# A change to a kernel

A Trainium2 kernel in Tile for eight cores. Each change is traced through the code before it is run; then its result is given, and at the end why.

## The inputs

From the reference program:

~~~python
kernel_name = 'mk_xattn_ffn_d2_seqx_r4_72fc23'
~~~

The reference program's inputs, by name, type and shape, before any split over the cores:

~~~text
x: bfloat16 [4, 512, 256]
ctx_1024: bfloat16 [4, 512, 256]
L0_xattn_Wq: bfloat16 [256, 256]
L0_xattn_bq: bfloat16 [256]
L0_xattn_Wk: bfloat16 [256, 256]
L0_xattn_bk: bfloat16 [256]
L0_xattn_Wv: bfloat16 [256, 256]
L0_xattn_bv: bfloat16 [256]
L0_xattn_Wo: bfloat16 [256, 256]
L0_xattn_bo: bfloat16 [256]
L0_ffn_W_up: bfloat16 [1024, 256]
L0_ffn_W_down: bfloat16 [256, 1024]
L0_ffn_W_q: bfloat16 [512, 256]
L0_ffn_keys: bfloat16 [4, 64, 2, 64]
L0_ffn_down_embed: bfloat16 [1024, 256]
L0_ffn_up_embed: bfloat16 [1024, 256]
L1_xattn_Wq: bfloat16 [256, 256]
L1_xattn_Wk: bfloat16 [256, 256]
L1_xattn_Wv: bfloat16 [256, 256]
L1_ffn_ln_gamma: bfloat16 [256]
L1_ffn_ln_beta: bfloat16 [256]
L1_ffn_gate_w: bfloat16 [8, 256]
L1_ffn_w1: bfloat16 [8, 512, 256]
L1_ffn_w2: bfloat16 [8, 256, 512]
~~~

## The kernel

This version passes the check below. Parts that the changes do not touch are left out, as marked.

~~~python
from contextlib import ExitStack
import concourse.bass as bass
from concourse import mybir
from concourse.kernels.custom_comms.mesh import tile_mesh_allgather_device
AF = mybir.ActivationFunctionType
ALU = mybir.AluOpType
AX = mybir.AxisListType
BF = mybir.dt.bfloat16
F32 = mybir.dt.float32
I32 = mybir.dt.int32
F16 = mybir.dt.float16
EPS = 1e-5
WARM = 9
LMIN, LMAX = 1e-15, 1e15
def input_shard_spec():
    return {
        "x": (("core_a", "core_b"), "hbm", None),
# ... lines 18 to 40 stand in the diff
def nosync(tc, later, earlier):
    tc.add_manual_dep(
        later.ins, earlier.ins.name, mybir.DependencyInfo(mybir.DependencyClass.NoSync, mybir.DependencyReason.DATA), reason="engine order"
    )
def load_and_prep(tc, nc, k, ins, st):
    const = st.enter_context(tc.sbuf_pool(name="const", bufs=1))
    k.const = const
    zero = const.tile([128, 512], BF, name="zero")
    nc.vector.memset(zero[:], 0.0)
    hot = k.pss.tile([128, 512], F32, name="hot", tag="s")
    for _ in range(WARM):
        nc.tensor.matmul(hot[:], lhsT=zero[:, 0:128], rhs=zero[:], start=True, stop=True)
    sync, act_q = nc.sync, nc.scalar
    nc.scalar.preload_act_table_set("exp_and_others")
    xb = const.tile([128, 2, 256], BF, name="xb")
    sync.dma_start(out=xb[:], in_=ins["x"][0].rearrange("(t p) d -> p t d", p=128))
    k.x0 = xb
    k.rows = const.tile([1, 3, 256], BF, name="rows")
    def row(i, n):
        act_q.dma_start(out=k.rows[:, i, :], in_=ins["L0_xattn_" + n][None, :])
    def tr(name, src, rows, cols):
        t = const.tile([128, cols // 128, rows], BF, name=name)
        sync.dma_start_transpose(
            out=t[:] if cols > 128 else t[:, 0, :], in_=src if isinstance(src, bass.AP) else src[:, :]
        )
        return t
    k.wqT, k.wkT, k.wvT = [None, None], [None, None], [None, None]
    k.ctxT = tr("ctxT", ins["ctx_1024"][0], 512, 256)
    k.wqT[0] = tr("wqT", ins["L0_xattn_Wq"], 256, 256)
    k.wkT[0] = tr("wkT", ins["L0_xattn_Wk"], 256, 256)
    row(0, "bq")
    k.wvT[0] = tr("wvT", ins["L0_xattn_Wv"], 256, 256)
    row(1, "bv")
    k.keysT = tr("keysT", ins["L0_ffn_keys"].rearrange("h k p n -> (h k) (p n)"), 256, 128)
    k.woT = tr("woT", ins["L0_xattn_Wo"], 256, 256)
    row(2, "bo")
    k.wrT = tr("wrT", ins["L0_ffn_W_q"], 512, 256)
    k.deT = tr("deT", ins["L0_ffn_down_embed"], 1024, 256)
    k.wkT[1] = tr("wkT1", ins["L1_xattn_Wk"], 256, 256)
    k.wvT[1] = tr("wvT1", ins["L1_xattn_Wv"], 256, 256)
    k.wupT = tr("wupT", ins["L0_ffn_W_up"], 1024, 256)
    k.ue = const.tile([128, 8, 256], BF, name="ue")
    sync.dma_start(out=k.ue[:], in_=ins["L0_ffn_up_embed"].rearrange("(a p) d -> p a d", p=128))
    k.wdnT = tr("wdnT", ins["L0_ffn_W_down"], 256, 1024)
    k.gate = const.tile([8, 256], BF, name="gate")
    sync.dma_start(out=k.gate[:], in_=ins["L1_ffn_gate_w"][:, :])
    k.gam = const.tile([128, 2], BF, name="gam")
    k.bet = const.tile([128, 2], BF, name="bet")
    with nc.allow_non_contiguous_dma(reason="small columns"):
        sync.dma_start(out=k.gam[:], in_=ins["L1_ffn_ln_gamma"].rearrange("(a p) -> p a", p=128))
        sync.dma_start(out=k.bet[:], in_=ins["L1_ffn_ln_beta"].rearrange("(a p) -> p a", p=128))
    k.wqT[1] = tr("wqT1", ins["L1_xattn_Wq"], 256, 256)
    k.w1T = tr("w1T", ins["L1_ffn_w1"].rearrange("e f c -> (e f) c"), 4096, 256)
    k.w2T = tr("w2T", ins["L1_ffn_w2"].rearrange("e c f -> (e c) f"), 2048, 512)
    ident = const.tile([128, 128], BF, name="ident")
    nc.gpsimd.memset(ident[:], 1.0)
    di = k.work.tile([128, 4, 256], F32, name="di", tag="di", bufs=1)
    nc.gpsimd.affine_select(
# ... lines 99 to 106 stand in the diff
    nc.vector.memset(k.ecol[:], 2.718281828459045)
    hmask = const.tile([128, 8], F32, name="hmask")
    nc.vector.tensor_reduce(out=hmask[:], in_=ident[:].rearrange("p (j d) -> p j d", j=8), op=ALU.add, axis=AX.X)
    k.heads = const.tile([128, 8, 128], BF, name="heads")
    nc.vector.tensor_copy(k.heads[:], hmask[:, :, None].to_broadcast([128, 8, 128]))
    hc = const.tile([128, 2], F32, name="hc")
    nc.vector.memset(hc[:, 0:1], 0.0)
    nc.vector.memset(hc[:, 1:2], 256.0)
    half = nc.vector.partition_id() % 2
    k.hsel = const.tile([128, 1], F32, name="hsel")
    nc.vector.tensor_copy(k.hsel[:], hc[:, bass.ds(half, 1)])
    nc.gpsimd.iota(di[:], pattern=[[-128, 4], [1, 256]], base=0, channel_multiplier=-1, allow_small_or_imprecise_dtypes=True)
    nc.scalar.activation(di[:], di[:], AF.Abs, bias=k.hsel[:, 0:1])
    k.tw = const.tile([128, 4, 256], BF, name="tw")
    nc.scalar.activation(k.tw[:], di[:], AF.Exp, scale=-0.1)
LAT = {"P": 0.2, "A": 0.15, "V": 0.14, "G": 0.16, "N": 0.2}
SELF = {"P": 0.0, "A": 0.14, "V": 0.12, "G": 0.1, "N": 0.0}
SLACK = 0.2
BIAS = {
    "att0.0A": 8.5, "att0.0P": -4.1, "att0.1A": 1.1, "att0.1P": -1.0, "att0.1V": -1.2, "att1.0A": 3.1, "att1.0P": 0.2,
    "att1.1A": 54.2, "att1.1P": -5.6, "exp.0A": -11.2, "exp.0P": 0.3, "exp.0V": 16.8, "exp.1A": -14.5, "exp.1P": -37.9,
    "exp.1V": 1.9, "flagP": 18.9, "flagV": -7.1, "gate.0G": 15.7, "gate.0P": 74.0, "gate.0V": -14.9, "gate.1G": 3.5,
    "gate.1P": 53.1, "gate.1V": 5.5, "grid.0P": 10.0, "grid.0V": 1.4, "grid.1A": -9.9, "grid.1P": 14.0, "grid.1V": 2.0,
    "gwP": 4.5, "gwV": 8.5, "keysG": -29.7, "kv0A": -8.0, "kv1A": 0.6, "lna0.0G": 1.0, "lna0.0V": -2.9, "lna0.1G": 1.9,
    "lna0.1P": -0.8, "lna0.1V": -32.5, "lna1.0G": 1.8, "lna1.0P": -5.6, "lna1.0V": 43.6, "lna1.1G": -0.2, "lna1.1P": -1.6,
    "lna1.1V": 2.9, "lnf0.0G": -0.4, "lnf0.0P": -6.3, "lnf0.0V": -4.7, "lnf0.1G": 12.7, "lnf0.1V": 47.2, "lnf1.0G": -22.4,
    "lnf1.0P": -1.0, "lnf1.1G": 0.8, "lnf1.1P": 38.8, "lnf1.1V": -0.4, "mlp.0A": 1.3, "mlp.0P": 22.1, "mlp.0V": 11.8,
    "mlp.1A": 3.3, "mlp.1P": -30.4, "mlp.1V": -22.5, "norm0.0V": 8.3, "norm0.1V": -2.1, "norm1.0V": 6.7, "norm1.1V": -9.9,
    "out.0P": 1.7, "out.0V": 1.1, "out.1P": -53.8, "out.1V": 5.8, "q0.0P": 8.0, "q0.0V": 12.4, "q0.1P": 9.6, "q0.1V": 6.9,
    "q1.0P": -6.3, "q1.0V": 23.8, "q1.1P": 14.6, "q1.1V": 16.1, "ret.0A": -2.9, "ret.0G": -19.9, "ret.0P": -14.8,
    "ret.0V": 22.5, "ret.1A": -10.7, "ret.1G": -23.0, "ret.1P": -1.5, "ret.1V": 1.0,
}
SLOTS = {"ps2": 2, "ps1": 4, "p": 4, "pb": 4, "E": 2, "Q": 2, "X": 8, "hT1": 3, "QT": 2, "xh": 2, "qb": 2, "sr": 4}
class Op:
    __slots__ = ("engs", "fn", "deps", "users", "al", "prio", "left", "done", "eng", "keys", "name", "group", "table", "num")
class Plan:
    def __init__(self, arrive):
        self.ops, self.wr, self.rd, self.slot = [], {}, {}, {}
        self.arrive, self.at = arrive, ""
    def op(self, engs, fn, r=(), w=(), al=(), after=(), table=None):
        o = Op()
        o.engs, o.fn, o.al, o.users, o.done = engs, fn, dict(al), [], None
        o.deps = set(after)
        for key in r:
            o.deps.update(self.wr.get(key, ()))
        for key in w:
            if key in o.al:
                continue
            o.deps.update(self.wr.get(key, ()))
            o.deps.update(self.rd.get(key, ()))
        o.keys = [key for key in (*r, *w)]
        o.num = len(self.ops)
        o.name, o.group, o.table = w[0], self.at + min(engs, key=engs.get), table
        for key in r:
            self.rd.setdefault(key, []).append(o)
        for key in w:
            self.wr.setdefault(key, []).append(o)
        for key, pool in o.al.items():
            self.slot[key] = pool
        self.ops.append(o)
        return o
    def order(self, slack):
# ... lines 169 to 176 left out
        for o in reversed(self.ops):
            best = 0.0
            for u in o.users:
                best = max(best, u.prio + 0.15)
            o.prio = best + min(o.engs.values()) + BIAS.get(o.group, 0.0)
        free, table = {"P": 4.6, "A": 2.2, "V": 2.2, "G": 1.8, "N": 0.0}, "exp"
# ... lines 183 to 186 left out
        def slots(o):
            at = 0.0
            for key, pool in o.al.items():
# ... lines 190 to 193 left out
                for kk in held:
                    us = touch[kk]
                    if all(u.done is not None for u in us):
                        ends.append((max(u.done + LAT[u.eng] for u in us), kk))
# ... lines 198 to 203 left out
        while ready:
            cands = []
            for o in ready:
# ... lines 207 to 212 left out
                for e, dur in o.engs.items():
                    s = max(at, free[e])
                    for d in o.deps:
                        s = max(s, d.done + (SELF[e] if d.eng == e else LAT[d.eng]))
                    if e == "A" and o.table and o.table != table:
# ... lines 218 to 226 left out
            for key, pool in o.al.items():
# ... lines 228 to 230 left out
                if len(held) >= SLOTS[pool]:
                    ends = []
                    for kk in held:
                        if all(u.done is not None for u in touch[kk]):
                            ends.append((max(u.done + LAT[u.eng] for u in touch[kk]), kk))
                    held.remove(min(ends)[1])
                held.append(key)
            o.eng, o.done = e, end
            if e == "A" and o.table:
                table = o.table
# ... lines 241 to 248 left out
                if u.left == 0:
                    ready.append(u)
        assert len(out) == len(self.ops)
        return out
    def emit(self, nc):
        if not ORDER:
            for _, o in self.order(SLACK):
                o.fn(o.eng)
            return
        seen, table = set(), "exp"
        for word in ORDER.split():
            o, e = self.ops[int(word[:-1])], word[-1]
            assert e in o.engs and o not in seen and seen.issuperset(o.deps)
            seen.add(o)
            if e == "A" and o.table not in (None, table):
                table = o.table
                nc.scalar.preload_act_table_set(table + "_and_others")
            o.fn(e)
        assert len(seen) == len(self.ops)
class Now:
    def op(self, engs, fn, r=(), w=(), al=(), after=(), table=None):
        fn(min(engs, key=engs.get))
def copy_by(nc, e, out, in_, relu=False):
    if e == "A":
        nc.scalar.activation(out, in_, AF.Relu if relu else AF.Copy)
    elif relu:
        nc.vector.tensor_scalar(out=out, in0=in_, scalar1=0.0, scalar2=None, op0=ALU.max)
    else:
        nc.vector.tensor_copy(out, in_)
def program(nc, k, S, yout, true_max):
    w, C = k.work, k.const
    T = k.T = {}
    ps1 = lambda shape, dt, name: k.psm.tile(shape, dt, name=name, tag="m")
    ps2 = lambda shape, dt, name: k.pss.tile(shape, dt, name=name, tag="s")
    x1, x2, x3 = (w.tile([128, 2, 256], F32, name=n, tag=n, bufs=1) for n in ("x1", "x2", "x3"))
    XS = {"x0": k.x0, "x1": x1, "x2": x2, "x3": x3}
    def layernorm(t, src, tag):
# ... lines 286 to 304 stand in the diff
            for a in range(2):
                nc.tensor.transpose(pt[:, a, :], T["xh" + n][:, a * 128 : (a + 1) * 128], k.ident[:])
# ... lines 307 to 314 stand in the diff
    def queries(layer, t, xt):
        n, S.at = f"{layer}.{t}", f"q{layer}.{t}"
        def project(e):
            qp = T["qp" + n] = ps1([128, 2, 128], F32, "qp")
            xT = T[xt]
            for g in range(2):
                for a in range(2):
                    nc.tensor.matmul(
                        qp[:, g, :],
                        lhsT=k.wqT[layer][:, a, g * 128 : g * 128 + 128],
                        rhs=xT[:, a, :],
                        start=a == 0,
                        stop=a == 1 and layer == 1,
                    )
                if layer == 0:
                    nc.tensor.matmul(
                        qp[:, g, :], lhsT=k.rows[:, 0, g * 128 : g * 128 + 128], rhs=k.ones[:], start=False, stop=True
                    )
        def copy(e):
            qb = T["qb" + n] = w.tile([128, 2, 128], BF, name="qb", tag="qb")
            qp = T["qp" + n]
            if layer == 0:
                nc.vector.tensor_scalar(out=qb[:], in0=qp[:], scalar1=2.5, scalar2=None, op0=ALU.mult)
            else:
                nc.vector.tensor_scalar(out=qb[:], in0=qp[:], scalar1=0.0, scalar2=None, op0=ALU.max)
        def mask(g):
            def f(e):
                if g == 0:
                    T["QT" + n] = w.tile([128, 2, 8, 128], BF, name="QT", tag="QT")
                (nc.gpsimd if e == "G" else nc.vector).tensor_tensor(
                    out=T["QT" + n][:, g],
                    in0=T["qb" + n][:, g, None, :].to_broadcast([128, 8, 128]),
                    in1=k.heads[:],
                    op=ALU.mult,
                )
            return f
        S.op({"P": 0.5 if layer == 0 else 0.3}, project, r=[xt, f"wq{layer}"], w=["qp" + n], al={"qp" + n: "ps1"})
# ... lines 352 to 355 left out
        S.at = f"kv{layer}"
        KT = C.tile([128, 2, 512], BF, name=f"KT{layer}")
        V = C.tile([128, 4, 16, 17], BF, name=f"V{layer}")
# ... lines 359 to 400 left out
    def attention(layer, t):
        n, S.at = f"{layer}.{t}", f"att{layer}.{t}"
        KT, V = k.KT[layer], k.V[layer]
        mT = true_max_rows(nc, k, layer, t, T["QT" + n], KT) if true_max else None
        escale = 0.25 if layer else 0.1
        def unit(i):
# ... lines 407 to 427 left out
            def expo(e):
                p = T["p" + u] = w.tile([128, 8, 128], BF, name="p", tag="p", bufs=4)
                nc.scalar.activation(p[:], T["s" + u][:], AF.Exp, scale=escale)
            def weigh(e):
                pb = T["pb" + u] = w.tile([128, 8, 128], BF, name="pb", tag="pb", bufs=4)
                (nc.gpsimd if e == "G" else nc.vector).tensor_tensor(
# ... lines 434 to 436 left out
                    op=ALU.mult,
# ... lines 438 to 455 left out
            S.op({"A": 0.905}, expo, r=["s" + u], w=["p" + u], al={"p" + u: "p"}, table="exp")
# ... lines 457 to 463 left out
    def normalise(layer, t, dt):
        n, S.at = f"{layer}.{t}", f"norm{layer}.{t}"
        def inv(e):
            nc.vector.reciprocal(k.rall[:, layer, t, :], T["o" + n][:, :, 16])
        def mul(e):
            on = T["on" + n] = w.tile([128, 16, 16], dt, name="on", tag=f"on{layer}")
            rl = k.rall[:, layer, t, :]
            nc.vector.tensor_tensor(
                out=on[:], in0=T["o" + n][:, :, 0:16], in1=rl[:, :, None].to_broadcast([128, 16, 16]), op=ALU.mult
# ... lines 473 to 475 left out
    def project_out(t):
        S.at = f"out.{t}"
# ... lines 478 to 490 left out
        def add(e):
            nc.vector.tensor_tensor(out=x1[:, t, :], in0=k.x0[:, t, :], in1=T[f"yo.{t}"][:], op=ALU.add)
# ... lines 493 to 495 left out
        S.op({"V": 0.34}, add, r=[f"yo.{t}"], w=[f"x1.{t}"])
    def retrieve(t):
        xk, S.at = f"xTf0.{t}", f"ret.{t}"
        D = lambda name: f"{name}.{t}"
# ... lines 500 to 506 left out
                            qp[64 * q : 64 * q + 64, h, :], lhsT=wr[:, a, q, h, :], rhs=T[xk][:, a, :], start=a == 0, stop=a == 1
                        )
        def rcopy(e):
            rq = T[D("rqs")] = w.tile([128, 4, 128], BF, name="rqs", tag="rqs")
            copy_by(nc, e, rq[:], T[D("rq")][:])
        def smul(e):
            sim = T[D("sim")] = ps1([128, 4, 2, 64], F32, "sim")
            for h in range(4):
                nc.tensor.matmul(sim[:, h, :, :], lhsT=T[D("rqs")][:, h, :], rhs=k.kbd[:, h, :], start=True, stop=True)
        def lists(hh):
            def f(e):
                if hh == 0:
                    T[D("xi")] = w.tile([128, 4, 2, 8], F32, name="xi", tag="xi")
                    T[D("yi")] = w.tile([128, 4, 8], F32, name="yi", tag="yi")
                xi, yi, sim = T[D("xi")], T[D("yi")], T[D("sim")]
                for h in (hh, hh + 1):
                    nc.vector.max(xi[:, h, 0, :], sim[:, h, 0, 0:16])
                    nc.vector.max(xi[:, h, 1, :], sim[:, h, 0, 16:64])
                    nc.vector.max(yi[:, h, :], sim[:, h, 1, :])
            return f
        def sums(e):
            al = T[D("al")] = w.tile([128, 4, 2, 20], F32, name="al", tag="al")
            xi, yi = T[D("xi")], T[D("yi")]
            c0 = 0
            for i0, ni, nj in ((0, 1, 8), (1, 1, 4), (2, 1, 2), (3, 1, 2), (4, 4, 1)):
                m = ni * nj
                x = xi[:, :, :, i0 : i0 + ni]
                y = yi[:, :, None, 0:nj]
                nc.vector.tensor_tensor(
                    out=al[:, :, :, c0 : c0 + m],
                    in0=x.to_broadcast([128, 4, 2, m]) if ni == 1 else x,
                    in1=y.to_broadcast([128, 4, 2, m]),
                    op=ALU.add,
                )
                c0 += m
        def best(e):
            al = T[D("al")]
# ... lines 544 to 557 stand in the diff
            for h in range(4):
                nc.vector.max(out8[:, h, :], al[:, h, 1, :])
            te = T[D("te")] = w.tile([128, 2, 4, 8], F32, name="te", tag="te")
            nb = negm[:, :, None].to_broadcast([128, 4, 8])
            nc.vector.tensor_tensor(out=te[:, 0], in0=top[:], in1=nb, op=ALU.add)
            nc.vector.tensor_tensor(out=te[:, 1], in0=out8[:], in1=nb, op=ALU.add)
            m = T[D("msk")] = w.tile([128, 4, 8], F32, name="msk", tag="msk")
            nc.vector.tensor_tensor(out=m[:], in0=out8[:], in1=thr[:, :, None].to_broadcast([128, 4, 8]), op=ALU.is_ge)
        def small(e):
# ... lines 567 to 576 stand in the diff
            nc.gpsimd.tensor_tensor(out=m[:], in0=m[:], in1=T[D("rz")][:, :, None].to_broadcast([128, 4, 8]), op=ALU.mult)
            nc.gpsimd.tensor_scalar(out=m[:], in0=m[:], scalar1=T[D("G1")][:, 511:512], scalar2=None, op0=ALU.mult)
        def gmul(i):
            def f(e):
                gp = T[D(f"gp{i}")] = ps1([128, 512], F32, "gpx")
                for a in range(2):
                    nc.tensor.matmul(
                        gp[:], lhsT=T[xk][:, a, :], rhs=k.deT[:, a, i * 512 : i * 512 + 512], start=a == 0, stop=a == 1
                    )
            return f
        def gcopy(i):
            def f(e):
                if D("G") not in T:
                    T[D("G")] = w.tile([128, 1024], BF, name="G", tag="G")
                copy_by(nc, e, T[D("G")][:, i * 512 : i * 512 + 512], T[D(f"gp{i}")][:])
                T[D(f"G{i}")] = T[D("G")][:, i * 512 : i * 512 + 512]
            return f
        S.op({"P": 0.57}, rmul, r=[xk, "wr"], w=[D("rq")], al={D("rq"): "ps1"})
        S.op({"A": 0.48, "V": 0.6}, rcopy, r=[D("rq")], w=[D("rqs")])
        S.op({"P": 0.27}, smul, r=[D("rqs"), "kbd"], w=[D("sim")], al={D("sim"): "ps1"})
# ... lines 597 to 607 stand in the diff
            S.op({"A": 0.48, "V": 0.6}, gcopy(i), r=[key], w=[D(f"G{i}")])
        S.op({"G": 0.95}, last, r=[D("ee"), D("rz"), D("G1")], w=[D("msk")])
    def grid(t, h):
        n, S.at = f"{t}.{h}", f"grid.{t}"
        def scores(e):
            s = T["sg" + n] = ps2([128, 1024], F32, "sg")
            for i in range(2):
                c = slice(i * 512, i * 512 + 512)
                nc.tensor.matmul(s[:, c], lhsT=T[f"rqs.{t}"][:, h, :], rhs=k.kgrid[:, h, c], start=True, stop=True)
        def expo(e):
            E = T["E" + n] = w.tile([128, 1024], BF, name="E", tag="E")
            nc.scalar.activation(E[:], T["sg" + n][:], AF.Exp, bias=T[f"negm.{t}"][:, h : h + 1])
        def pick(e):
            Q = T["Q" + n] = w.tile([128, 1024], BF, name="Q", tag="Q")
            nc.vector.scalar_tensor_tensor(
                out=Q[:], in0=T["sg" + n][:], scalar=T[f"thr.{t}"][:, h : h + 1], in1=T["E" + n][:], op0=ALU.is_ge, op1=ALU.mult
            )
        def times(e):
            X = T["X" + n] = w.tile([128, 1024], BF, name="X", tag="X", bufs=8)
            (nc.gpsimd if e == "G" else nc.vector).tensor_tensor(
# ... lines 628 to 634 stand in the diff
        S.at = f"exp.{t}"
        def clamped(e):
            wl = w.tile([128, 4, 8], F32, name="wl", tag="wl")
            T[f"wl1.{t}"] = w.tile([128, 1], F32, name="wl1", tag="wl1")
            nc.scalar.activation(wl[:], T[f"msk.{t}"][:], AF.Silu, accum_out=T[f"wl1.{t}"][:])
        S.op({"A": 0.23}, clamped, r=[f"msk.{t}"], w=[f"wl1.{t}"], table="silu")
        for h in range(4):
            n = f"{t}.{h}"
            def act(e, n=n, h=h):
                X = T["X" + n]
                nc.scalar.activation(X[:], X[:], AF.Silu, scale=T[f"rz.{t}"][:, h : h + 1])
            def add(e, n=n):
                X = T["X" + n]
                nc.vector.tensor_tensor(out=X[:, 1023:1024], in0=X[:, 1023:1024], in1=T[f"wl1.{t}"][:], op=ALU.add)
            def flip(e, n=n, h=h):
                if h == 0:
                    T[f"wt.{t}"] = ps2([128, 8, 128], F32, "wt")
                wt, X = T[f"wt.{t}"], T["X" + n]
                for c in range(8):
                    nc.tensor.matmul(
                        wt[:, c, :],
                        lhsT=X[:, c * 128 : c * 128 + 128],
                        rhs=k.ident[:],
                        start=(h == 0 and c % 4 == 0),
                        stop=(h == 3 and c % 4 == 3),
                        skip_group_check=True,
                    )
            S.op({"A": 1.04}, act, r=[f"rz.{t}"], w=["X" + n], table="silu")
            if h == 0:
                S.op({"V": 0.07}, add, r=[f"wl1.{t}"], w=["X" + n])
            S.op({"P": 0.52}, flip, r=["X" + n], w=[f"wt.{t}"], al={f"wt.{t}": "ps2"} if h == 0 else ())
        def up(e):
            ps = T[f"up.{t}"] = ps2([128, 8, 128], F32, "up")
            for c in range(8):
                for a in range(2):
                    nc.tensor.matmul(
                        ps[:, c, :], lhsT=k.wupT[:, a, c * 128 : c * 128 + 128], rhs=T[f"xTf0.{t}"][:, a, :], start=a == 0, stop=a == 1
                    )
        def gate(e):
            hT = T[f"hT.{t}"] = w.tile([128, 8, 128], BF, name="hT", tag="hT")
            nc.scalar.activation(hT[:], T[f"up.{t}"][:], AF.Silu)
        def wcopy(e):
            WT = T[f"WT.{t}"] = w.tile([128, 8, 128], BF, name="WT", tag="WT")
            copy_by(nc, e, WT[:], T[f"wt.{t}"][:])
        def dense(i):
            def f(e):
                if i == 0:
                    T[f"y.{t}"] = ps1([128, 256], F32, "y")
                for c in range(4 * i, 4 * i + 4):
                    nc.tensor.matmul(T[f"y.{t}"][:], lhsT=T[f"hT.{t}"][:, c, :], rhs=k.wdnT[:, c, :], start=c == 0, stop=False)
            return f
        def sparse(i):
            def f(e):
                for c in range(4 * i, 4 * i + 4):
                    nc.tensor.matmul(T[f"y.{t}"][:], lhsT=T[f"WT.{t}"][:, c, :], rhs=k.ue[:, c, :], start=False, stop=c == 7)
            return f
        def add2(e):
            nc.vector.tensor_tensor(out=x2[:, t, :], in0=x1[:, t, :], in1=T[f"y.{t}"][:], op=ALU.add)
        S.op({"P": 1.07}, up, r=[f"xTf0.{t}", "wup"], w=[f"up.{t}"], al={f"up.{t}": "ps2"})
        S.op({"A": 0.905}, gate, r=[f"up.{t}"], w=[f"hT.{t}"], table="silu")
        S.op({"V": 1.13, "A": 0.92}, wcopy, r=[f"wt.{t}"], w=[f"WT.{t}"])
        for i in range(2):
            S.op({"P": 0.53}, dense(i), r=[f"hT.{t}", "wdn"], w=[f"y.{t}"], al=() if i else {f"y.{t}": "ps1"})
        for i in range(2):
            S.op({"P": 0.53}, sparse(i), r=[f"WT.{t}", "ue"], w=[f"y.{t}"])
        S.op({"V": 0.34}, add2, r=[f"y.{t}", f"x1.{t}"], w=[f"x2.{t}"])
# ... lines 701 to 715 stand in the diff
                nc.tensor.matmul(lp[:], lhsT=T["xT" + n][:, a, :], rhs=k.gg[:, a, :], start=a == 0, stop=a == 1)
# ... lines 717 to 746 stand in the diff
            def f(e):
                if i == 0:
                    T[f"mu{t}.{ep}"] = ps2([128, 2, 4, 128], F32, "mu")
                ps, xT = T[f"mu{t}.{ep}"], T[f"xTf1.{t}"]
                for f in range(4):
                    c = (2 * ep + i) * 512 + f * 128
                    for a in range(2):
                        nc.tensor.matmul(ps[:, i, f, :], lhsT=k.w1T[:, a, c : c + 128], rhs=xT[:, a, :], start=a == 0, stop=a == 1)
            return f
        def gelu(ep, ii):
            def f(e):
                if ii[0] == 0:
                    T[f"hT1{t}.{ep}"] = w.tile([128, 2, 4, 128], BF, name="hT1", tag="hT1", bufs=3)
                i = slice(ii[0], ii[-1] + 1)
                nc.scalar.activation(T[f"hT1{t}.{ep}"][:, i], T[f"mu{t}.{ep}"][:, i], AF.Gelu)
            return f
        def down(ep, i):
            def f(e):
                if i == 0:
                    T[f"ye{t}.{ep}"] = ps1([128, 2, 256], F32, "ye")
                ex = 2 * ep + i
                for f in range(4):
                    nc.tensor.matmul(
                        T[f"ye{t}.{ep}"][:, i, :],
                        lhsT=T[f"hT1{t}.{ep}"][:, i, f, :],
                        rhs=k.w2T[:, f, ex * 256 : ex * 256 + 256],
                        start=f == 0,
                        stop=f == 3,
                    )
            return f
        def add(ep, i):
            ex = 2 * ep + i
            def f(e):
                nc.vector.scalar_tensor_tensor(
                    out=yout[t][:, 0:256] if ex == 7 else acc[:],
                    in0=T[f"ye{t}.{ep}"][:, i, :],
                    scalar=T[f"comb.{t}"][:, ex : ex + 1],
                    in1=x3[:, t, :] if ex == 0 else acc[:],
                    op0=ALU.mult,
                    op1=ALU.add,
                )
            return f
        for ep in range(4):
            mu, hT, ye = (f"{x}{t}.{ep}" for x in ("mu", "hT1", "ye"))
            S.op({"P": 0.53}, up(ep, 0), r=[f"xTf1.{t}", "w1"], w=[mu], al={mu: "ps2"})
            S.op({"P": 0.53}, up(ep, 1), r=[f"xTf1.{t}", "w1", mu], w=[mu + "b"])
            if ep < 3:
                S.op({"A": 0.93}, gelu(ep, (0, 1)), r=[mu, mu + "b"], w=[hT, hT + "b"], al={hT: "hT1"}, table="gelu")
            else:
                S.op({"A": 0.48}, gelu(ep, (0,)), r=[mu], w=[hT], al={hT: "hT1"}, table="gelu")
# ... lines 797 to 804 stand in the diff
            layernorm(t, "x0", "a0")
            queries(0, t, f"xTa0.{t}")
    else:
        layernorm(0, "x0", "a0")
        queries(0, 0, "xTa0.0")
        project_kv(0)
        layernorm(1, "x0", "a0")
        queries(0, 1, "xTa0.1")
        prep_keys(nc, k, S)
    for t in range(2):
        attention(0, t)
    if not true_max:
        project_kv(1)
        prep_gate(nc, k, S)
    for t in range(2):
        normalise(0, t, BF)
        project_out(t)
        layernorm(t, "x1", "f0")
        retrieve(t)
        for h in range(4):
            grid(t, h)
    for t in range(2):
        experts(t)
    for t in range(2):
        layernorm(t, "x2", "a1")
        queries(1, t, f"xTa1.{t}")
    for t in range(2):
        attention(1, t)
    for t in range(2):
        def add3(e, t=t):
            on = T[f"on1.{t}"]
            (nc.gpsimd if e == "G" else nc.vector).tensor_tensor(
                out=x3[:, t, :], in0=x2[:, t, :], in1=on[:].rearrange("p h d -> p (h d)"), op=ALU.add
            )
        normalise(1, t, F32)
        S.op({"V": 0.34, "G": 0.6}, add3, r=[f"on1.{t}", f"x2.{t}"], w=[f"x3.{t}"])
        layernorm(t, "x3", "f1")
# ... lines 842 to 844 left out
def prep_keys(nc, k, S):
    const, keysT, S.at = k.const, k.keysT, "keys"
    k.kbd = const.tile([128, 4, 128], BF, name="kbd")
    k.kgrid = const.tile([128, 4, 1024], BF, name="kgrid")
# ... lines 849 to 865 left out
def prep_gate(nc, k, S):
    T, C, S.at = k.T, k.const, "gw"
# ... lines 868 to 870 left out
    k.gb = C.tile([128, 8], F32, name="gb")
# ... lines 872 to 875 left out
    def fold(e):
        nc.vector.tensor_copy(gT[:], T["gp"][:])
        nc.vector.tensor_tensor(out=k.gg[:], in0=gT[:], in1=k.gam[:, :, None].to_broadcast([128, 2, 8]), op=ALU.mult)
# ... lines 879 to 888 left out
    S.op({"V": 0.07}, lambda e: nc.vector.tensor_copy(k.gb[:], T["gbp"][:]), r=["gbp"], w=["gb"])
def true_max_rows(nc, k, layer, t, QT, KT):
    w = k.work
    mx = w.tile([128, 16], F32, name="tmx", tag="tmx")
    for n in range(8):
# ... lines 894 to 899 left out
        nc.vector.tensor_reduce(out=mx[:, 2 * n : 2 * n + 2], in_=s[:], op=ALU.max, axis=AX.X)
    nm = w.tile([128, 8, 16], BF, name="tnm", tag="tnm")
    nc.vector.memset(nm[:, 2:8, :], 0.0)
    nc.vector.tensor_scalar(out=nm[:, 0, :], in0=mx[:], scalar1=-1.0, scalar2=None, op0=ALU.mult)
    lo = w.tile([128, 16], F32, name="tlo", tag="tlo")
    nc.vector.tensor_tensor(out=lo[:], in0=mx[:], in1=nm[:, 0, :], op=ALU.add)
    nc.vector.tensor_scalar(out=nm[:, 1, :], in0=lo[:], scalar1=-1.0, scalar2=None, op0=ALU.mult)
# ... lines 907 to 909 left out
    for h in range(16):
        nc.vector.tensor_scalar(out=mT[:, h, :], in0=pt[:], scalar1=k.sl[:, h : h + 1], scalar2=None, op0=ALU.mult)
    return mT
def prep_true_max(nc, k):
    w = k.work
    k.sl = w.tile([128, 16], F32, name="sl", tag="sl")
    nc.vector.tensor_tensor(out=k.sl[:], in0=k.ident[:, 0:16], in1=k.ident[:, 16:32], op=ALU.add)
# ... lines 917 to 922 left out
    for t in range(2):
        nc.vector.tensor_scalar(
            out=k.B[:, t], in0=di[:, :, t * 128 : t * 128 + 128], scalar1=-1.0, scalar2=None, op0=ALU.mult
# ... lines 926 to 930 left out
    nc.vector.tensor_scalar(out=k.BQ[:], in0=bi[:], scalar1=-1.0, scalar2=None, op0=ALU.mult)
def safe_rows(nc, k, S, out):
    w = k.work
    S.at = "flag"
    def count(e):
# ... lines 936 to 940 left out
        nc.vector.scalar_tensor_tensor(
            out=ok2[:], in0=r, scalar=1.0 / LMIN, in1=ok[:], op0=ALU.is_le, op1=ALU.mult, accum_out=cnt[:]
# ... lines 943 to 945 left out
def unsafe_flag(nc, k, S, safe):
    w, T = k.work, k.T
    flag = k.const.tile([1, 1], I32, name="flag")
# ... lines 949 to 967 left out
def kernel(tc, ins, outs):
    nc = tc.nc
    k = K()
    with ExitStack() as st:
# ... lines 972 to 974 left out
        k.KT, k.V = {}, {}
        with tc.manual_schedule(engines=ENGINES):
            load_and_prep(tc, nc, k, ins, st)
            k.rall = k.const.tile([128, 2, 2, 16], F32, name="rall")
            k.onec = k.const.tile([128, 1], BF, name="onec")
            nc.vector.memset(k.onec[:], 1.0)
            yout = [k.const.tile([128, n], BF, name=f"yout{t}") for t, n in enumerate((258, 256))]
            every = [k.const.tile([128, 8, n], BF, name=f"every{t}") for t, n in enumerate((258, 256))]
# ... lines 983 to 994 left out
            for t in range(2):
                S.op(
                    {"V": 0.07},
                    lambda e, t=t: nc.vector.tensor_copy(every[t][:, 0, 0:1], k.T[f"comb.{t}"][:, 0:1]),
                    r=[f"comb.{t}"],
                    w=[f"every.{t}"],
                )
            S.op({"N": 3.5}, lambda e: publish(0), r=["acc.0", "every.0", "safe"], w=["pub.0"])
# ... lines 1003 to 1010 left out
~~~

## The check

Each version is built for the chip and then run in the instruction-level simulator with its race detector on. The run must end, and the outputs must be finite and agree with the reference within bounds. A version can fail by a data race, a semaphore race, a deadlock, NaN or inf, wrong values, a read of memory that it has not written, or a refusal by the build. The simulator fills memory that was never written with NaN and refuses most reads of bytes that still belong to an earlier tile. Tile gives a tile its slot at its first write; tiles of one tag take their slots in the order in which the code first writes them, while other ready work may be reordered; a deadlock over slots is found when the kernel is built.

## Change 1, to the kernel above

~~~diff
--- before.py
+++ after.py
@@ -18,23 +18,7 @@
         "ctx_1024": (("core_a", "core_b"), None, None),
     }
 ORDER = (
-    "0V 1G 19V 2V 20G 3P 4V 5P 21V 9P 6V 7V 13P 10A 14P 37P 8V 28G 15A 41P 38A 22P 16P 31G 23V 42A 11P 39V 32G 45P 12A 43V "
-    "40P 49P 46A 29G 44P 17P 50A 47V 53P 30G 18V 24P 54A 57P 34G 51V 48P 55V 58A 61P 33G 52P 56P 25V 62A 59V 65P 36G 26V "
-    "101P 66A 60P 35G 63V 77P 102A 67V 64P 78A 69P 27V 68P 70A 103P 116V 117V 93P 79V 118P 104A 73P 119V 94A 120P 71V 74A "
-    "72P 121V 85P 122V 105P 86A 81P 123G 95V 106P 82A 75V 108P 89P 124V 76P 90A 125P 87V 97P 83V 126A 80P 109P 91V 98A 127P "
-    "84P 107V 128A 88P 99V 92P 96P 110A 129P 147P 113V 130V 100P 143P 131V 138P 159V 132V 140P 139A 133V 111P 141A 134V "
-    "148A 160V 161P 135V 162A 149V 144A 163P 164V 136A 151P 145V 152A 155P 165V 150G 137V 166G 146V 156A 142G 153V 157V "
-    "212P 203A 167V 158V 154G 202A 168P 206A 112V 169V 204V 114P 170P 115V 208A 205P 171V 210A 207P 172P 209P 173V 213A "
-    "211P 174V 190P 214A 175V 215P 186P 176V 216P 177V 217P 178V 187A 218P 179A 181P 188V 191A 183P 184A 194P 192V 182A "
-    "195A 198P 193V 196V 189G 199A 180V 230P 200V 185G 221A 197V 201V 220A 224A 222V 223P 219V 238V 226A 225P 239G 228A "
-    "227P 240V 241P 242V 231A 229P 243P 232A 244V 233P 245V 234P 235P 246V 256P 259P 257A 236P 260A 262P 237V 258P 247V "
-    "263A 271P 261P 248G 272A 265P 249V 264P 266A 250P 268P 251V 252P 269A 274P 253V 267P 254V 275A 277P 270P 255V 278A "
-    "273P 280P 276P 281A 283P 279P 284A 286P 304V 305V 282P 287A 295P 306V 307V 285P 296A 289P 308G 288P 290A 292P 309V "
-    "312V 310P 293A 298P 313G 311V 291P 299A 314P 301P 315V 294P 302A 297P 300P 316G 353P 303P 354P 318V 390V 346P 355A "
-    "347P 317V 357P 356A 391V 319V 348A 358P 320V 321V 332P 349P 322G 350P 333P 323V 326V 324P 334A 339P 325V 327G 328P "
-    "340P 329V 335P 341A 336P 330G 337V 375P 338V 342P 376P 344V 343P 377A 331V 361P 345V 392V 362P 351V 368P 352V 363A "
-    "369P 359V 378P 370A 360V 364P 393N 365P 366V 371P 367V 372P 373V 382P 374V 383P 384A 379P 380V 385A 386P 381V 387P "
-    "394V 388V 395P 396V 389V"
+    ""
 )
 class K:
     pass
@@ -99,8 +83,6 @@
         out=ident[:], in_=ident[:], pattern=[[1, 128]], compare_op=ALU.is_equal, fill=0.0, base=0, channel_multiplier=-1
     )
     k.ident = ident
-    k.mhalf = const.tile([128, 2], F32, name="mhalf")
-    nc.vector.memset(k.mhalf[:], -0.5)
     k.ones = const.tile([1, 128], BF, name="ones")
     nc.vector.memset(k.ones[:], 1.0)
     k.ecol = const.tile([128, 8], F32, name="ecol")
@@ -286,19 +268,18 @@
         n, S.at = f"{tag}.{t}", f"ln{tag}.{t}"
         xin = XS[src][:, t, :]
         def stats(e):
-            stt = w.tile([128, 6], F32, name="bnst", tag="bnst")
+            stt = T["bn" + n] = w.tile([128, 6], F32, name="bnst", tag="bnst")
             nc.vector.bn_stats(stt[:], xin)
+        def moments(e):
             mv = T["mv" + n] = w.tile([128, 2], F32, name="mv", tag="mv" + tag)
-            nc.vector.bn_aggr(mv[:], stt[:])
-            rs = T["rs" + n] = w.tile([128, 2], F32, name="rs", tag="rs" + tag)
-            nc.vector.tensor_scalar(out=rs[:, 0:1], in0=mv[:, 1:2], scalar1=EPS, scalar2=None, op0=ALU.add)
+            nc.vector.bn_aggr(mv[:], T["bn" + n][:])
         def root(e):
-            rs = T["rs" + n]
-            nc.gpsimd.tensor_tensor(out=rs[:, 1:2], in0=rs[:, 0:1], in1=k.mhalf[:, 0:1], op=ALU.pow)
+            rs = T["rs" + n] = w.tile([128, 1], F32, name="rs", tag="rs" + tag)
+            nc.gpsimd.tensor_scalar(out=rs[:], in0=T["mv" + n][:, 1:2], scalar1=EPS, scalar2=-0.5, op0=ALU.add, op1=ALU.pow)
         def scale(e):
             xh = T["xh" + n] = w.tile([128, 256], BF, name="xh", tag="xh")
             nc.vector.tensor_scalar(
-                out=xh[:], in0=xin, scalar1=T["mv" + n][:, 0:1], scalar2=T["rs" + n][:, 1:2], op0=ALU.subtract, op1=ALU.mult
+                out=xh[:], in0=xin, scalar1=T["mv" + n][:, 0:1], scalar2=T["rs" + n][:, 0:1], op0=ALU.subtract, op1=ALU.mult
             )
         def flip(e):
             pt = T["xtp" + n] = ps1([128, 2, 128], BF, "xtp")
@@ -307,8 +288,9 @@
         def copy(e):
             xT = T["xT" + n] = w.tile([128, 2, 128], BF, name="xT", tag="xT" + tag)
             copy_by(nc, e, xT[:], T["xtp" + n][:])
-        S.op({"V": 0.72}, stats, r=[f"{src}.{t}"], w=["mv" + n, "ve" + n])
-        S.op({"G": 0.51}, root, r=["ve" + n], w=["rs" + n])
+        S.op({"V": 0.335}, stats, r=[f"{src}.{t}"], w=["bn" + n])
+        S.op({"V": 0.075}, moments, r=["bn" + n], w=["mv" + n])
+        S.op({"G": 0.51}, root, r=["mv" + n], w=["rs" + n])
         S.op({"V": 0.32}, scale, r=[f"{src}.{t}", "mv" + n, "rs" + n], w=["xh" + n], al={"xh" + n: "xh"})
         S.op({"P": 0.15}, flip, r=["xh" + n], w=["xtp" + n], al={"xtp" + n: "ps1"})
         S.op({"V": 0.2, "A": 0.27}, copy, r=["xtp" + n], w=["xT" + n])
@@ -544,14 +526,17 @@
             top = T[D("top")] = w.tile([128, 4, 8], F32, name="top", tag="top")
             for h in range(4):
                 nc.vector.max(top[:, h, :], al[:, h].rearrange("p a b -> p (a b)"))
+        def minus(e):
             negm = T[D("negm")] = w.tile([128, 4], F32, name="negm", tag="negm")
-            nc.vector.tensor_scalar(out=negm[:], in0=top[:, :, 0], scalar1=-1.0, scalar2=None, op0=ALU.mult)
+            nc.vector.tensor_scalar(out=negm[:], in0=T[D("top")][:, :, 0], scalar1=-1.0, scalar2=None, op0=ALU.mult)
+            mag = T[D("mag")] = w.tile([128, 4], F32, name="mag", tag="mag")
+            m = T[D("top")][:, :, 0]
+            nc.vector.scalar_tensor_tensor(out=mag[:], in0=m, scalar=-1.0, in1=m, op0=ALU.mult, op1=ALU.max)
         def limit(e):
-            top, negm = T[D("top")], T[D("negm")]
-            mag = w.tile([128, 4], F32, name="mag", tag="mag")
-            nc.vector.tensor_tensor(out=mag[:], in0=top[:, :, 0], in1=negm[:], op=ALU.max)
             thr = T[D("thr")] = w.tile([128, 4], F32, name="thr", tag="thr")
-            nc.vector.scalar_tensor_tensor(out=thr[:], in0=mag[:], scalar=-1e-5, in1=top[:, :, 7], op0=ALU.mult, op1=ALU.add)
+            nc.vector.scalar_tensor_tensor(
+                out=thr[:], in0=T[D("mag")][:], scalar=-1e-5, in1=T[D("top")][:, :, 7], op0=ALU.mult, op1=ALU.add
+            )
         def clamped(e):
             al, top, negm, thr = (T[D(x)] for x in ("al", "top", "negm", "thr"))
             out8 = w.tile([128, 4, 8], F32, name="out8", tag="out8")
@@ -567,10 +552,11 @@
             ee = T[D("ee")] = w.tile([128, 2, 4, 8], F32, name="ee", tag="ee")
             nc.scalar.activation(ee[:], T[D("te")][:], AF.Exp)
         def zsum(e):
-            zz = w.tile([128, 4], F32, name="zz", tag="zz")
+            zz = T[D("zz")] = w.tile([128, 4], F32, name="zz", tag="zz")
             nc.vector.tensor_reduce(out=zz[:], in_=T[D("ee")][:, 0], op=ALU.add, axis=AX.X)
+        def zinv(e):
             rz = T[D("rz")] = w.tile([128, 4], F32, name="rz", tag="rz")
-            nc.vector.reciprocal(rz[:], zz[:])
+            nc.vector.reciprocal(rz[:], T[D("zz")][:])
         def last(e):
             m = T[D("msk")]
             nc.gpsimd.tensor_tensor(out=m[:], in0=m[:], in1=T[D("ee")][:, 1], op=ALU.mult)
@@ -597,11 +583,13 @@
         S.op({"V": 0.66}, lists(0), r=[D("sim")], w=[D("l0")])
         S.op({"V": 0.66}, lists(2), r=[D("sim"), D("l0")], w=[D("l2")])
         S.op({"V": 0.51}, sums, r=[D("l0"), D("l2")], w=[D("al")])
-        S.op({"V": 0.64}, best, r=[D("al")], w=[D("top")])
-        S.op({"V": 0.27}, limit, r=[D("top")], w=[D("thr")])
-        S.op({"V": 0.69}, clamped, r=[D("al"), D("top"), D("thr")], w=[D("te"), D("msk")])
+        S.op({"V": 0.44}, best, r=[D("al")], w=[D("top")])
+        S.op({"V": 0.15}, minus, r=[D("top")], w=[D("negm"), D("mag")])
+        S.op({"V": 0.08}, limit, r=[D("top"), D("mag")], w=[D("thr")])
+        S.op({"V": 0.69}, clamped, r=[D("al"), D("top"), D("negm"), D("thr")], w=[D("te"), D("msk")])
         S.op({"A": 0.15}, small, r=[D("te")], w=[D("ee")], table="exp")
-        S.op({"V": 0.32}, zsum, r=[D("ee")], w=[D("rz")])
+        S.op({"V": 0.1}, zsum, r=[D("ee")], w=[D("zz")])
+        S.op({"V": 0.095}, zinv, r=[D("zz")], w=[D("rz")])
         for i in range(2):
             key = D(f"gp{i}")
             S.op({"P": 0.55}, gmul(i), r=[xk, "de"], w=[key], al={key: "ps1"})
@@ -628,7 +616,7 @@
                 out=X[:], in0=T["Q" + n][:], in1=T[f"G.{t}"][:], op=ALU.mult
             )
         S.op({"P": 0.54}, scores, r=[f"rqs.{t}", f"kg{h}0", f"kg{h}1"], w=["sg" + n], al={"sg" + n: "ps2"})
-        S.op({"A": 1.0}, expo, r=["sg" + n, f"top.{t}"], w=["E" + n], al={"E" + n: "E"}, table="exp")
+        S.op({"A": 1.0}, expo, r=["sg" + n, f"negm.{t}"], w=["E" + n], al={"E" + n: "E"}, table="exp")
         S.op({"V": 1.2}, pick, r=["sg" + n, "E" + n, f"thr.{t}"], w=["Q" + n], al={"Q" + n: "Q"})
         S.op({"V": 0.61, "G": 2.07}, times, r=["Q" + n, f"G0.{t}", f"G1.{t}"], w=["X" + n], al={"X" + n: "X"})
     def experts(t):
@@ -701,15 +689,12 @@
     def choose(t):
         n, S.at = f"f1.{t}", f"gate.{t}"
         def var(e):
-            mv, rs = T["mv" + n], T["rs" + n]
-            v2 = T["v2" + n] = w.tile([128, 4], F32, name="v2", tag="v2")
-            nc.vector.tensor_scalar(
-                out=v2[:, 1:2], in0=mv[:, 1:2], scalar1=rs[:, 1:2], scalar2=rs[:, 1:2], op0=ALU.mult, op1=ALU.mult
-            )
-            nc.vector.tensor_scalar(out=v2[:, 2:3], in0=v2[:, 1:2], scalar1=EPS, scalar2=None, op0=ALU.add)
+            v2 = T["v2" + n] = w.tile([128, 2], F32, name="v2", tag="v2")
+            rs = T["rs" + n][:, 0:1]
+            nc.vector.tensor_scalar(out=v2[:, 0:1], in0=T["mv" + n][:, 1:2], scalar1=rs, scalar2=rs, op0=ALU.mult, op1=ALU.mult)
         def root(e):
             v2 = T["v2" + n]
-            nc.gpsimd.tensor_tensor(out=v2[:, 3:4], in0=v2[:, 2:3], in1=k.mhalf[:, 0:1], op=ALU.pow)
+            nc.gpsimd.tensor_scalar(out=v2[:, 1:2], in0=v2[:, 0:1], scalar1=EPS, scalar2=-0.5, op0=ALU.add, op1=ALU.pow)
         def mul(e):
             lp = T["lp" + n] = ps1([128, 8], F32, "lp")
             for a in range(2):
@@ -717,30 +702,39 @@
         def logits(e):
             lg = T["lg" + n] = w.tile([128, 8], F32, name="lg", tag="lg")
             nc.vector.scalar_tensor_tensor(
-                out=lg[:], in0=T["lp" + n][:], scalar=T["v2" + n][:, 3:4], in1=k.gb[:], op0=ALU.mult, op1=ALU.add
+                out=lg[:], in0=T["lp" + n][:], scalar=T["v2" + n][:, 1:2], in1=k.gb[:], op0=ALU.mult, op1=ALU.add
             )
+        def most(e):
             mx = T["mx" + n] = w.tile([128, 8], F32, name="mx", tag="mx")
-            nc.vector.max(mx[:], lg[:])
+            nc.vector.max(mx[:], T["lg" + n][:])
+        def less(e):
             lm = T["lm" + n] = w.tile([128, 8], F32, name="lm", tag="lm")
-            nc.vector.tensor_scalar(out=lm[:], in0=lg[:], scalar1=mx[:, 0:1], scalar2=None, op0=ALU.subtract)
+            nc.vector.tensor_scalar(out=lm[:], in0=T["lg" + n][:], scalar1=T["mx" + n][:, 0:1], scalar2=None, op0=ALU.subtract)
         def expo(e):
             ge = T["ge" + n] = w.tile([128, 8], F32, name="ge", tag="ge")
             nc.gpsimd.tensor_tensor(out=ge[:], in0=k.ecol[:], in1=T["lm" + n][:], op=ALU.pow)
         def weights(e):
             ge, lg, mx = T["ge" + n], T["lg" + n], T["mx" + n]
-            gz = w.tile([128, 2], F32, name="gz", tag="gz")
+            gz = T["gz" + n] = w.tile([128, 2], F32, name="gz", tag="gz")
             nc.vector.tensor_reduce(out=gz[:, 0:1], in_=ge[:], op=ALU.add, axis=AX.X)
-            cm = w.tile([128, 8], F32, name="cm", tag="cm")
+            cm = T["cm" + n] = w.tile([128, 8], F32, name="cm", tag="cm")
             nc.vector.scalar_tensor_tensor(out=cm[:], in0=lg[:], scalar=mx[:, 1:2], in1=ge[:], op0=ALU.is_ge, op1=ALU.mult)
+        def share(e):
+            gz = T["gz" + n]
             nc.vector.reciprocal(gz[:, 1:2], gz[:, 0:1])
+        def scaled(e):
             comb = T[f"comb.{t}"] = w.tile([128, 8], F32, name="comb", tag="comb")
-            nc.vector.tensor_scalar(out=comb[:], in0=cm[:], scalar1=gz[:, 1:2], scalar2=None, op0=ALU.mult)
-        S.op({"V": 0.39}, var, r=["mv" + n, "rs" + n], w=["v2" + n])
+            nc.vector.tensor_scalar(out=comb[:], in0=T["cm" + n][:], scalar1=T["gz" + n][:, 1:2], scalar2=None, op0=ALU.mult)
+        S.op({"V": 0.07}, var, r=["mv" + n, "rs" + n], w=["v2" + n])
         S.op({"G": 0.51}, root, r=["v2" + n], w=["v3" + n])
         S.op({"P": 0.06}, mul, r=["xT" + n, "gg"], w=["lp" + n], al={"lp" + n: "ps1"})
-        S.op({"V": 0.6}, logits, r=["lp" + n, "v3" + n, "gb"], w=["lg" + n])
-        S.op({"G": 1.65}, expo, r=["lg" + n], w=["ge" + n])
-        S.op({"V": 0.55}, weights, r=["ge" + n, "lg" + n], w=[f"comb.{t}"])
+        S.op({"V": 0.14}, logits, r=["lp" + n, "v3" + n, "gb"], w=["lg" + n])
+        S.op({"V": 0.08}, most, r=["lg" + n], w=["mx" + n])
+        S.op({"V": 0.07}, less, r=["lg" + n, "mx" + n], w=["lm" + n])
+        S.op({"G": 1.65}, expo, r=["lm" + n], w=["ge" + n])
+        S.op({"V": 0.22}, weights, r=["ge" + n, "lg" + n, "mx" + n], w=["gz" + n])
+        S.op({"V": 0.075}, share, r=["gz" + n], w=["gr" + n])
+        S.op({"V": 0.133}, scaled, r=["gz" + n, "gr" + n], w=[f"comb.{t}"])
     def mlps(t):
         acc, S.at = w.tile([128, 256], F32, name="acc", tag="acc"), f"mlp.{t}"
         def up(ep, i):
@@ -797,8 +791,8 @@
                 S.op({"A": 0.48}, gelu(ep, (1,)), r=[mu, mu + "b", hT], w=[hT + "b"], table="gelu")
             S.op({"P": 0.53}, down(ep, 0), r=[hT, "w2"], w=[ye], al={ye: "ps1"})
             S.op({"P": 0.53}, down(ep, 1), r=[hT, hT + "b", "w2", ye], w=[ye + "b"])
-            S.op({"V": 0.46}, add(ep, 0), r=[ye, f"comb.{t}", f"x3.{t}"], w=[f"acc.{t}"])
-            S.op({"V": 0.46}, add(ep, 1), r=[ye, ye + "b", f"comb.{t}", f"x3.{t}"], w=[f"acc.{t}"])
+            S.op({"V": 0.41}, add(ep, 0), r=[ye, f"comb.{t}", f"x3.{t}"], w=[f"acc.{t}"])
+            S.op({"V": 0.41}, add(ep, 1), r=[ye, ye + "b", f"comb.{t}", f"x3.{t}"], w=[f"acc.{t}"])
     if true_max:
         prep_true_max(nc, k)
         for t in range(2):
~~~

### Trace

1. Hunks in order.
 - ORDER becomes the empty string.
 - `k.mhalf` and its memset go.
 - layernorm: `stats` splits into `stats` and `moments`; `bnst` becomes `T["bn"+n]`; `rs` shrinks to [128,1] and is first written by GpSimd `root`, a two-op tensor_scalar; keys become `bn`, `mv`, `rs`.
 - retrieve: `minus` is split from `best` and writes `negm` and `mag`; `limit` reads `mag` by name; `zsum` splits into `zsum` and `zinv` through `T["zz"]`; keys follow.
 - grid: `expo` waits on `negm.{t}` instead of `top.{t}`.
 - choose: `v2` shrinks to 2 columns; `logits` splits in three, `weights` in three; keys `mx`, `lm`, `gz`, `gr` are new.
 - mlps: cost 0.46 becomes 0.41.

2. Empty ORDER. `if not ORDER:` leads to `for _, o in self.order(SLACK): o.fn(o.eng)` and returns. The old words, with op numbers up to 396, are never parsed, so the changed op count cannot trip `seen.issuperset(o.deps)`. `order` reads only `o.engs`, `o.al`, `o.deps`, `BIAS.get(..., 0.0)` and `SLOTS[pool]`. The pools named by changed ops, `xh` and `ps1`, are both in SLOTS. Group names come from `S.at`, unchanged, and a missing name gives 0.0.

3. Does this path lose the activation tables, given that the other branch calls `preload_act_table_set`? `Now.op` ignores `table` and runs the same Silu and Gelu functions without a preload, in the passing kernel. The Trainium skill's ScalarE page says that a compiler pass puts a load before each activation that needs one. The missing call costs placement, not values.

4. Can the list scheduler wedge on slots? The printed part of `slots` counts a holder as free only if `all(u.done is not None for u in us)`, and the eviction loop applies the same test, so an emitted order gives a slot away only after all users of the old tile were emitted. One state could still run out of candidates: `wt.0` and `wt.1` hold both `ps2` slots while some `sg0.h` is unplaced. `flip` for t=1 carries BIAS `exp.1P` = -37.9, against `grid.0P` = 10.0, which pushes `wt.1` late. The filter for candidates is partly left out, so this remains a residual risk, not a fault shown by the lines.

5. `bnst` is now alive across two Vector ops, is absent from SLOTS, and has one tag for eight layernorms. Could three be live? The work pool's `bufs` line is left out; `xh`, `E`, `Q`, `qb` and `QT` pass no `bufs` and are planned with 2, so the pool depth is consistent with 2. First trip: stats a0.0 and a0.1 may both precede their moments, filling two slots. Stats f0.0 reads `x1.0`, which needs `o`, `QT`, `qb`, `xT`, `xh` and `mv` of a0.0, so moments a0.0 is already emitted. Middle trip: a1.0 needs `x2.0`, which needs `xTf0.0` and so moments f0.0. Last trip: f1.1 needs `x3.1`, behind a1.1. Each t has at most one live `bnst`, so at most two in all; the Vector queue then never puts a third ahead of the moments that would release its slot.

6. The other newly exposed tiles: `zz`, `mag`, `negm`, `mx`, `lm`, `gz` and `cm` are made once per t, hence two tiles per tag in this plan. At depth 2 no reuse occurs there. `rs` and `mv` carry the tag suffix, again two each.

7. Layernorm names. `stats` writes `T["bn"+n]`; `moments` has r=`bn` and writes `T["mv"+n]`; `root` has r=`mv`, creates `rs` and writes its only column; `scale` has r=`mv`,`rs` and reads `rs[:, 0:1]`. Every reader follows its writer in deps, so T holds the entry when the function runs, and Tile places the cross-engine waits from the tile accesses. Does a stale `rs[:, 1:2]` remain? `scale` and `var` both now use column 0.

8. Is `nc.gpsimd.tensor_scalar(... op0=ALU.add, op1=ALU.pow)` acceptable? The operands are in SBUF, as GpSimd requires, and are F32, with immediates. `last` already issues a GpSimd tensor_scalar, and the removed line issued GpSimd `pow` through tensor_tensor. The two-op immediate form is the riskiest new instruction; the Trainium skill does not say that it is refused. The value is (var+1e-5)^-0.5, equal to the two-instruction form up to rounding.

9. `mhalf`: its two printed readers, both roots, are rewritten. No other printed line names it.

10. Retrieve. `minus` depends on `top`; mag = max(-m, m), the same as max(top0, negm). Both inputs are the same SBUF view, so they start in one quadrant. `limit` waits on `top` and `mag`. `clamped` reads al, top, negm and thr, and all four are in its r list. Grid `expo` reads `negm` with key `negm.{t}`, written by `minus`. If it had kept `top`, T could lack `negm`; the hunk `f"negm.{t}"` closes this. `pick` keeps `thr`. `zinv` writes `rz` under key `rz`, which `last` and `act` await.

11. Choose. `var` writes v2[:,0:1]; `root` reads column 0 and writes column 1 under key `v3`; `logits` awaits `v3` and reads 1:2 of a two-wide tile, in bounds. `most` writes mx; `less` awaits lg and mx; GpSimd `expo` awaits lm. `weights` reads ge, lg and mx, all listed. `cm` is filled inside `weights`, under key `gz`; `scaled` awaits `gz` and `gr`, so both `cm` and gz[:,1:2] are written first. In `logits` only `lp` comes from PSUM, within the one-PSUM-input rule for VectorE.

12. Do unprinted users depend on removed keys? `ve` was read only by the printed root. The `negm` value formerly travelled with key `top`, and its printed consumers are rewired. `safe_rows` is partly left out, and what it shows concerns row sums. `Now` runs functions at once in program order, and each split pair is listed writer first, so the fallback branch also finds its names.

13. Weighing: no certain fault appears on the printed lines. The riskiest access is `bnst` across two ops, closed by `S.op({"V": 0.075}, moments, r=["bn" + n], w=["mv" + n])` together with the x1/x2/x3 chain. What remains is a slot cycle in the scheduler's own order, or a build complaint about the GpSimd add/pow form. The forecast is a pass.

Verdict before the run: it passes the check (chance of passing: 83 in 100).

### Result

The version was refused by the build.

~~~text
AssertionError: tensor_scalar on nc.gpsimd: op0=add and op1=pow must each be one of bypass, add, subtract, mult, max, min, is_equal, is_gt, is_ge, is_le, is_lt, the Pool engine's TENSOR_SCALAR op set (neuron-cc: NCC_IXCG966 "Instruction engine check failed (Pool)"; a bit-vector op pair is a Vector-engine-only form there, NCC_IBIR766). not_equal and the bit-vector ops run on nc.vector.tensor_scalar; divide, pow, mod and abs_max on neither engine's tensor_scalar
~~~

## Trying a fix

The message refuses a `nc.gpsimd` `tensor_scalar` with op0=add and op1=pow: pow is outside the Pool set, and neither engine's `tensor_scalar` takes it. Step 8 suspected this form but let it pass. The change wrote it in layernorm's `root`, and the same slip stands in `choose`'s `root`. The passing version added EPS by a Vector `tensor_scalar` and raised to -0.5 by a GpSimd `tensor_tensor` against `k.mhalf`, which the change deleted. A repair can supply var + EPS and then that `tensor_tensor` pow, for which the constant returns. The add is in the Pool set, and placing it inside each `root` keeps `moments` and `var` single Vector instructions, keeps the narrower tiles and leaves every key as it is. Moving the pair to Vector would be refused too.

~~~diff
--- before.py
+++ after.py
@@ -84,4 +84,6 @@
     )
     k.ident = ident
+    k.mhalf = const.tile([128, 1], F32, name="mhalf")
+    nc.vector.memset(k.mhalf[:], -0.5)
     k.ones = const.tile([1, 128], BF, name="ones")
     nc.vector.memset(k.ones[:], 1.0)
@@ -276,5 +278,6 @@
         def root(e):
             rs = T["rs" + n] = w.tile([128, 1], F32, name="rs", tag="rs" + tag)
-            nc.gpsimd.tensor_scalar(out=rs[:], in0=T["mv" + n][:, 1:2], scalar1=EPS, scalar2=-0.5, op0=ALU.add, op1=ALU.pow)
+            nc.gpsimd.tensor_scalar(out=rs[:], in0=T["mv" + n][:, 1:2], scalar1=EPS, scalar2=None, op0=ALU.add)
+            nc.gpsimd.tensor_tensor(out=rs[:], in0=rs[:], in1=k.mhalf[:], op=ALU.pow)
         def scale(e):
             xh = T["xh" + n] = w.tile([128, 256], BF, name="xh", tag="xh")
@@ -695,5 +698,6 @@
         def root(e):
             v2 = T["v2" + n]
-            nc.gpsimd.tensor_scalar(out=v2[:, 1:2], in0=v2[:, 0:1], scalar1=EPS, scalar2=-0.5, op0=ALU.add, op1=ALU.pow)
+            nc.gpsimd.tensor_scalar(out=v2[:, 1:2], in0=v2[:, 0:1], scalar1=EPS, scalar2=None, op0=ALU.add)
+            nc.gpsimd.tensor_tensor(out=v2[:, 1:2], in0=v2[:, 1:2], in1=k.mhalf[:], op=ALU.pow)
         def mul(e):
             lp = T["lp" + n] = ps1([128, 8], F32, "lp")
~~~

Both forms now match printed lines that built before: a GpSimd `tensor_scalar` with one op, as in `last`, and a GpSimd pow through `tensor_tensor`. The in-place second instruction reads the same partitions, and Tile orders the pair. `k.mhalf` is written before any layernorm. The main risk is what the refusal hid: the order that `Plan.order` finds with an empty ORDER, which may meet a slot deadlock. Planned costs stay unchanged. Chance of passing: 82 in 100.

The patched version passed the check.

The run confirms that the patched version builds and passes under the order that `Plan.order` gives with an empty ORDER; it was not run on a chip. The patch cures the fault for the check, in both roots. It gives up the single-instruction `root`, and the planned cost stays 0.51 though each `root` now issues two GpSimd instructions. The add could also stand in an op of its own. The hunks were not tested one by one.

## Why change 1 failed

The deciding rule comes from the message: both ops of a Pool `tensor_scalar` must be on that instruction's list, and it depends on engine and op pair alone, so no schedule avoids it. Before the change these lines were protected by their form: EPS was added on Vector, and the power was a GpSimd `tensor_tensor` with `k.mhalf` as its exponent.

On a chip. The build refuses this version, so no program exists and nothing reaches a chip.

The trace in hindsight. Step 8 went wrong. It called the two-op immediate form "the riskiest new instruction", then let it pass for want of a rule against it. Its two supports were looked at separately: `last` shows a GpSimd `tensor_scalar` with `ALU.mult`, and the old root shows `pow` through `tensor_tensor`. Neither shows `pow` inside `tensor_scalar`.

The printed code held a hint. The passing kernel spent a tile, `k.mhalf`, to feed `pow` a tensor exponent, and `expo` in `choose` likewise takes `pow` through `tensor_tensor`, with `k.ecol` as the base; no printed line of that kernel has `pow` in a `tensor_scalar`. Step 9 treated the removal of `mhalf` as bookkeeping when it marked the switch of instruction form.

Step 2 was loose: the printed part of `order` also reads `o.users`, `o.group` and `o.table`, and the changed `expo` of `grid` names the pool `E` as well; `E` is in `SLOTS`, so its conclusion stands. Step 6 calls `negm`, `mx` and `lm` newly exposed, but in the passing kernel each already stood in `T` and was read by a later op; its count of two tiles per tag stands. Step 5 was not the error, but its depth of 2 for `bnst` is an inference, since the work pool's default depth is not printed. The patched version keeps the split `bn`, `zz` and `gz` tiles and passes, so the slot cycle that steps 4 and 13 held possible did not stop it.

To carry over. For any GpSimd `tensor_scalar`, new or rewritten from another form, check each of op0 and op1 against that engine's list for that instruction; `pow` passing in `tensor_tensor` says nothing of `tensor_scalar`, which takes it on neither GpSimd nor Vector.
